# Top-32 attention with relative bias, plus a feed-forward layer on quantised weights

A Trainium2 kernel in raw Bass, and a series of changes to it. Each change is traced through the code, then its result is given.

The first phase walks 8 batches in two chunks each: the Sync engine loads a chunk into `xa[u]`, the Vector engine normalises it, the Tensor engine projects it, and the Scalar and Vector engines split q and k into three bf16 parts in `parts[z]`, using `rest` for the remainder. After `a_done` reaches 5, a software pipeline runs 64 bodies of four periods, one group of four score tiles per period. For each group the Scalar engine copies scores out of PSUM, the Vector engine finds the 32nd largest value in `thresholds`, and `check` runs `full_search` on the tiles whose flag is set. The Scalar engine then takes exponentials, the Pool engine masks them, and the Tensor engine transposes them and multiplies by v. Raw semaphores, most with running counts, order the work, including dependent instructions on one engine.

## The inputs

The reference program's inputs, by name, type and shape:

~~~text
L0_attn_x: float32 [8, 1024, 256]
L0_attn_Wq: float32 [256, 256]
L0_attn_bq: float32 [256]
L0_attn_Wk: float32 [256, 256]
L0_attn_bk: float32 [256]
L0_attn_Wv: float32 [256, 256]
L0_attn_bv: float32 [256]
L0_attn_Wo: float32 [256, 256]
L0_attn_bo: float32 [256]
L0_attn_head_gates: float32 [16]
L0_attn_rel_bias: float32 [255, 16]
L0_ffn_k0: bool [512, 1024]
L0_ffn_k1: bool [1024, 1024]
L0_ffn_k2: bool [1024, 256]
L0_ffn_s0: float32 []
L0_ffn_s1: float32 []
L0_ffn_s2: float32 []
~~~

## The kernel

This version passes the check below. Parts that the changes do not touch are left out, as marked.

~~~python
from contextlib import ExitStack
import concourse.bass as bass
from concourse import mybir
ALU = mybir.AluOpType
ACT = mybir.ActivationFunctionType
AX = mybir.AxisListType
F32 = mybir.dt.float32
BF16 = mybir.dt.bfloat16
I32 = mybir.dt.int32
U8 = mybir.dt.uint8
P = 128
B, T, C = 8, 1024, 256
H, D = 16, 16
MAX_POS = 128
NREL = 2 * MAX_POS - 1
TOPK = 32
HID = 1024
KT = C // P
HT = HID // P
QT = T // P
TILES = B * T // P
PER = 4
GROUPS = B * H * QT // PER
BODIES = B * H // 2
LAG_O = H
NCH = 16
CH = T // NCH
CAND = NCH * 8
VC = D + 1
LOW = -3.0e38
EPS = 1e-5
HALF_ULP = 2.0 ** -24 * (1 + 2.0 ** -20)
TINY = 1e-38
BAND = 5 * P
GLEN = 768
PAIRS = ((0, 0), (1, 0), (2, 0), (0, 1), (1, 1), (0, 2))
ROWS = D * len(PAIRS)
R_LEFT, R_RIGHT = ROWS + 3, ROWS + 9
FB_STEPS = 8
N_FF, N_FFO = 9, 11
def build(nc, x, wq, wk, wv, wo, bq, bk, bv, bo, gates, relb, k0, k1, k2, s0, s1, s2, out):
    x_t = x.rearrange("b (n p) c -> (b n) p c", p=P)
    out_t = out.rearrange("b (n p) c -> (b n) p c", p=P)
    q_d = nc.dram_tensor("q_parts", (B * H, 3, D, T), BF16).ap()
    k_d = nc.dram_tensor("k_parts", (B * H, 3, D, T), BF16).ap()
    v_d = nc.dram_tensor("v_rows", (B * H, P, QT, VC), F32).ap()
    xt_d = nc.dram_tensor("xn_cols", (TILES, P, KT * P), F32).ap()
    g_d = nc.dram_tensor("bias_line", (H, 3, GLEN), BF16).ap()
    c_d = nc.dram_tensor("bias_const", (H, 9, T), BF16).ap()
    y_d = nc.dram_tensor("ffn_rows", (TILES, P, C), F32).ap()
    with ExitStack() as ctx:
        def sb(name, shape, dt):
            return ctx.enter_context(nc.sbuf_tensor(name, shape, dt))
        def sem(name):
            return ctx.enter_context(nc.semaphore(name))
        ps_s = ctx.enter_context(nc.psum_tensor("ps_s", [P, 2, T], F32))
        ps_t = ctx.enter_context(nc.psum_tensor("ps_t", [P, T], F32))
        ps_o = ctx.enter_context(nc.psum_tensor("ps_o", [P, 512], F32))
        ps_f = ctx.enter_context(nc.psum_tensor("ps_f", [P, 512], F32))
# ... lines 60 to 82 left out
        probs_t = sb("probs_t", [P, QT, PER * P], F32)
        cand = sb("cand", [P, 2, CAND], F32)
        best = sb("best", [P, 2, TOPK], F32)
        neg_t = sb("neg_t", [P, 8], F32)
        neg_m = sb("neg_m", [P, 8], F32)
        abs_t = sb("abs_t", [P, 2], F32)
        abs_t2 = sb("abs_t2", [P, 2], F32)
        counts = sb("counts", [P, 8], F32)
# ... lines 91 to 109 left out
        o_row = sb("o_row", [P, C], F32)
        xa = [scores[:, u, :].rearrange("p (j c) -> p j c", j=4) for u in range(2)]
        xn = scores[:, 2, :].rearrange("p (j c) -> p j c", j=4)
        xnt = [scores[:, 3 + u, :].rearrange("p (j k q) -> p j k q", j=4, k=KT) for u in range(2)]
# ... lines 114 to 118 left out
        w_k = hid[:, KT * C:2 * KT * C].rearrange("p (k n) -> p k n", k=KT)
        w_v = hid_t[:, 0:4, :].rearrange("p a q -> p (a q)").rearrange("p (k n) -> p k n", k=KT)
        v_tmp = probs[:, 3, :].rearrange("p (j c) -> p j c", j=4)
        flat_pt = probs_t[:, :, :].rearrange("p a t -> p (a t)")
        k1_u = flat_pt[:, 0:2048].bitcast(U8).rearrange("p (k n) -> p k n", k=HT)
        k0_u = flat_pt[:, 2048:3072].bitcast(U8).rearrange("p (k n) -> p k n", k=4)
        k2_u = flat_pt[:, 3072:3584].bitcast(U8).rearrange("p (k n) -> p k n", k=HT)
        flat_at = attn[:, :, :].rearrange("p a t -> p (a t)")
        v_out = flat_at[:, 0:H * 4 * VC].rearrange("p (h j c) -> p h j c", h=H, j=4)
        line = flat_at[0:H, 1100:1100 + GLEN]
        line_r = flat_at[0:H, 1900:1900 + GLEN]
        line_p = flat_at[0:H, 2700:2700 + 3 * GLEN // 2].bitcast(BF16).rearrange("p (r v) -> p r v", r=3)
        const9 = flat_at[0:H, 4000:4000 + 9 * 128].bitcast(BF16).rearrange("p (r v) -> p r v", r=9)
        zeros = flat_at[0:H, 5200:5200 + 256]
        stats = sb("stats", [P, 4, 6], F32)
        mv = sb("mv", [P, 4, 2], F32)
        std = sb("std", [P, 4], F32)
        rstd = sb("rstd", [P, 4], F32)
        small_in = sem("small_in")
        proj_in = sem("proj_in")
        bits_in = sem("bits_in")
        pool_step = sem("pool_step")
        consts_set = sem("consts_set")
        line_step = sem("line_step")
        line_out = sem("line_out")
        w0_diff = sem("w0_diff")
        w_set = sem("w_set")
        xa_in = [sem(f"xa_in{u}") for u in range(2)]
        xa_free = sem("xa_free")
        mv_set = sem("mv_set")
        std_set = sem("std_set")
        rstd_set = sem("rstd_set")
        xn_set = sem("xn_set")
        xnt_ps = sem("xnt_ps")
        xnt_set = sem("xnt_set")
        proj_ps = sem("proj_ps")
        vproj_ps = sem("vproj_ps")
        full_set = sem("full_set")
        part1_set = sem("part1_set")
        rest_set = sem("rest_set")
        part2_set = sem("part2_set")
        part3_set = sem("part3_set")
        vtmp_set = sem("vtmp_set")
        vout_set = sem("vout_set")
        xnt_out = sem("xnt_out")
        parts_out = [sem(f"parts_out{z}") for z in range(2)]
        vout_out = sem("vout_out")
        a_done = sem("a_done")
        qk_in = [sem(f"qk_in{b}") for b in range(2)]
        bias_in = sem("bias_in")
        v_in = [sem(f"v_in{b}") for b in range(2)]
        x_in = sem("x_in")
        y_in_s = sem("y_in_s")
        score_ps = sem("score_ps")
        score_set = sem("score_set")
        went_on = sem("went_on")
        top_step = sem("top_step")
        ln_step = sem("ln_step")
        thresh_set = sem("thresh_set")
        sign_set = sem("sign_set")
        flag_set = sem("flag_set")
        flag_ps = sem("flag_ps")
        flag_read = sem("flag_read")
        full_step = sem("full_step")
        signs_final = sem("signs_final")
        exp_set = sem("exp_set")
        masked = sem("masked")
        trans_ps = sem("trans_ps")
        trans_set = sem("trans_set")
        pv_ps = sem("pv_ps")
        pv_set = sem("pv_set")
        pvt_ps = sem("pvt_ps")
        osum_set = sem("osum_set")
        orz_set = sem("orz_set")
        attn_set = sem("attn_set")
        ff_ps = sem("ff_ps")
        ff_set = sem("ff_set")
        xb_set = sem("xb_set")
        y_set = sem("y_set")
        y_out = sem("y_out")
        arow_set = sem("arow_set")
        o_set = sem("o_set")
        o_out = sem("o_out")
        def ff_base(i, with_o):
            return i * N_FFO + (N_FF - N_FFO) * LAG_O if with_o else i * N_FF
        FF_TAIL = ff_base(BODIES, True) - 2 * (BODIES - LAG_O)
        def group(i, p, lag):
            return (i, p - lag) if p >= lag else (i - 1, p - lag + 4)
        def steps(i, p, first, tail):
            if tail:
                return False, p < 1, p < 2, p < 3
            return True, not first or p >= 1, not first or p >= 2, not first or p >= 3
        def whole(eng, body, tail):
            body(0, True, False)
            with eng.Fori(1, LAG_O) as i:
                body(i, False, False)
            with eng.Fori(LAG_O, BODIES) as i:
                body(i, False, True)
            tail()
        def store_chunk(sp, i, u):
            n = 2 * i + u
            sp.wait_ge(xnt_set, n + 1)
            sp.dma_start(xt_d[bass.ds(8 * i + 4 * u, 4)].rearrange("j p c -> p j c"),
                         xnt[u].rearrange("p j k q -> p j (k q)")).then_inc(xnt_out, 16)
            for z, dram in ((0, q_d), (1, k_d)):
                sp.wait_ge(part3_set, 2 * n + z + 1)
                for m in range(2):
                    for r in range(3):
                        sp.dma_start(dram[bass.ds(16 * i + 8 * m, 8), r, :, 512 * u:512 * (u + 1)],
                                     parts[z][:, r, m, :]).then_inc(parts_out[z], 16)
            sp.wait_ge(vout_set, n + 1)
            sp.dma_start(v_d[bass.ds(16 * i, H), :, 4 * u:4 * u + 4, :].rearrange("h p j c -> p h (j c)"),
                         v_out.rearrange("p h j c -> p h (j c)")).then_inc(vout_out, 16)
        block = ctx.enter_context(nc.Block())
        @block.sync
        def _(sp):
            for dst, src in ((line[:, 129:129 + NREL], relb), (line[:, 129 + NREL:129 + 2 * NREL], relb),
                             (qk_b[:, 0:2], bq), (qk_b[:, 2:4], bk),
                             (bv_r[:, :], bass.AP(bv.tensor, bv.offset, [[0, P], [1, C]])),
                             (bo_r[:, :], bass.AP(bo.tensor, bo.offset, [[0, P], [1, C]])),
                             (gate_r[:, :], bass.AP(gates.tensor, gates.offset, [[0, P], [1, H]])),
                             (s_r[:, 0:1], bass.AP(s0.tensor, s0.offset, [[0, P], [1, 1]])),
                             (s_r[:, 1:2], bass.AP(s1.tensor, s1.offset, [[0, P], [1, 1]])),
                             (s_r[:, 2:3], bass.AP(s2.tensor, s2.offset, [[0, P], [1, 1]]))):
                sp.dma_start(dst, src).then_inc(small_in, 16)
            for dst, src in ((w_q, wq), (w_k, wk), (w_v, wv), (w_o[:, :, :], wo)):
                sp.dma_start(dst, src.rearrange("(k p) n -> p k n", p=P)).then_inc(proj_in, 16)
            def load_chunk(i, u):
                sp.dma_start(xa[u], x_t[bass.ds(8 * i + 4 * u, 4)].rearrange("j p c -> p j c")
                             ).then_inc(xa_in[u], 16)
            load_chunk(0, 0)
            load_chunk(0, 1)
            with sp.Fori(0, B - 1) as i:
                for u in range(2):
                    sp.wait_ge(xa_free, 2 * i + u + 1)
                    load_chunk(i + 1, u)
                    store_chunk(sp, i, u)
            for u in range(2):
                store_chunk(sp, B - 1, u)
            for dst, src in ((k0_u, k0), (k1_u, k1), (k2_u, k2)):
                sp.dma_start(dst, src.rearrange("(k p) n -> p k n", p=P)).then_inc(bits_in, 16)
            sp.wait_ge(line_step, 9)
            sp.dma_start(g_d, line_p).then_inc(line_out, 16)
            for z in range(4):
                sp.dma_start(c_d[:, :, 256 * z:256 * (z + 1)], const9).then_inc(line_out, 16)
            sp.wait_ge(line_out, 80)
            sp.wait_ge(xnt_out, 16 * 2 * B)
            for z in range(2):
                sp.wait_ge(parts_out[z], 96 * 2 * B)
            sp.wait_ge(vout_out, 16 * 2 * B)
            sp.sem_inc(a_done, 1)
            sp.wait_ge(a_done, 5)
            def load_qk(i, b):
                bh = (i // H) * 2 * H + (i % H) + b * H
                qs, ks = q_d[bass.ds(bh, 1)], k_d[bass.ds(bh, 1)]
                def rep(a, part, n):
                    s = a[:, part]
                    return bass.AP(s.tensor, s.offset, [[0, n], [T, D], [1, T]])
                for dst, src in ((q_hat[b][0:48, :], qs[0]), (q_hat[b][48:80, :], qs[0, 0:2]),
                                 (q_hat[b][80:96, :], qs[0, 0]),
                                 (k_hat[b][0:48, :], rep(ks, 0, 3)), (k_hat[b][48:80, :], rep(ks, 1, 2)),
                                 (k_hat[b][80:96, :], ks[0, 2]),
                                 (k_hat[b][ROWS:R_RIGHT, :], c_d[bass.ds(i % H, 1)][0])):
                    sp.dma_start(dst, src).then_inc(qk_in[b], 16)
            def load_v(i, b):
                bh = (i // H) * 2 * H + (i % H) + b * H
                sp.dma_start(v_hat[b][:, 0:QT * VC], v_d[bass.ds(bh, 1)][0].rearrange("p a c -> p (a c)")
                             ).then_inc(v_in[b], 16)
            def body(i, first, with_o, first_o=False):
# ... lines 288 to 301 left out
                if not first:
                    sp.wait_ge(y_set, i)
                    sp.dma_start(y_d[bass.ds(i - 1, 1)][0], y_row[:, :]).then_inc(y_out, 16)
                if with_o:
# ... lines 306 to 320 left out
            with sp.Fori(LAG_O + 1, BODIES) as i:
                body(i, False, True)
            sp.wait_ge(y_set, BODIES)
            sp.dma_start(y_d[BODIES - 1], y_row[:, :]).then_inc(y_out, 16)
            sp.wait_ge(o_set, BODIES - LAG_O)
# ... lines 326 to 334 left out
        def _(pe):
# ... lines 336 to 364 left out
            pe.wait_ge(full_set, 4 * B)
            pe.sem_inc(a_done, 1)
            pe.wait_ge(a_done, 5)
            def score_tile(i, p, j, first):
# ... lines 369 to 371 left out
                for half in range(2):
                    lo, hi = 4 * half, 4 * half + 4
                    regions = ((R_LEFT, lo, min(hi, iq - 3)),
                               (ROWS, max(lo, iq - 3), min(hi, iq + 2)),
                               (R_RIGHT, max(lo, iq + 2), hi))
                    regions = [r for r in regions if r[1] < r[2]]
                    band = [r for r in regions if r[0] == ROWS]
# ... lines 379 to 389 left out
            def pv(i, p):
                b = p // 2
                pe.wait_ge(trans_set, 16 * i + 4 * p + 4)
                pe.wait_ge(v_in[b], 16 * i + 16)
                pe.wait_ge(orz_set, 4 * i + p)
                for kb in range(QT):
                    s = kb % 4
                    mm = pe.matmul(ps_o[32 * s:32 * s + 32, :], v_hat[b][:, kb * VC:kb * VC + 32],
                                   probs_t[:, kb, :], start=(kb < 4), stop=(kb >= 4),
                                   skip_group_check=True)
                mm.then_inc(pv_ps, 1)
            def pv_rows(i, p):
                pe.wait_ge(pv_set, 4 * i + p + 1)
                for j in range(PER):
                    mm = pe.transpose(ps_o[:, j * P:(j + 1) * P], o_cols[:, j * P:(j + 1) * P], ident[:, :])
                mm.then_inc(pvt_ps, 1)
            def flag_sum(i, p):
                pe.wait_ge(flag_set, 4 * i + p + 1)
                pe.wait_ge(trans_set, 16 * i + 4 * p)
                pe.matmul(ps_t[0:1, 0:5], ones[:, :], flags[:, :], start=True, stop=True).then_inc(flag_ps, 1)
            def trans_tile(i, p, j):
                t = 16 * i + 4 * p + j
                pe.wait_ge(masked, t + 1)
                if j == 0:
                    pe.wait_ge(flag_read, 4 * i + p + 1)
                else:
                    pe.wait_ge(trans_set, t)
                for kb in range(QT):
                    mm = pe.transpose(ps_t[:, kb * P:(kb + 1) * P], probs[:, j, kb * P:(kb + 1) * P],
                                      ident[:, :])
                mm.then_inc(trans_ps, 1)
# ... lines 421 to 495 left out
            def body(i, first, with_o):
                for p in range(4):
                    period(i, p, first=first, with_o=with_o)
            def tail():
                for p in range(3):
                    period(BODIES, p, tail=True)
                with pe.Fori(BODIES - LAG_O, BODIES) as n:
                    pe.wait_ge(arow_set, n + 1)
                    base = 2 * n + FF_TAIL - 9
                    ff_stage(base, 9)
                    ff_stage(base, 10)
# ... lines 507 to 509 left out
        def _(act):
# ... lines 511 to 513 left out
            with act.Fori(0, B) as i:
                for u in range(2):
# ... lines 516 to 522 left out
                    for z, ps in ((0, ps_s[:, 1, :]), (1, ps_t[:, :])):
                        act.wait_ge(proj_ps, 2 * n + z + 1)
                        act.wait_ge(rest_set, 2 * n)
                        for m in range(2):
                            ins = act.activation(full[z][:, 512 * m:512 * (m + 1)],
                                                 ps[:, 512 * m:512 * (m + 1)], ACT.Identity,
                                                 bias=(bq4 if z == 0 else qk_b)[:, 2 * z + m:2 * z + m + 1],
                                                 scale=0.25 if z == 0 else 1.0)
                        ins.then_inc(full_set, 1)
                        act.wait_ge(full_set, 2 * n + z + 1)
                        act.wait_ge(parts_out[z], 96 * n)
                        act.copy(parts[z][:, 0].rearrange("p m t -> p (m t)"), full[z]
                                 ).then_inc(part1_set, 1)
                        act.wait_ge(rest_set, 2 * n + z + 1)
                        act.copy(parts[z][:, 1].rearrange("p m t -> p (m t)"), rest).then_inc(part2_set, 1)
            act.wait_ge(part2_set, 4 * B)
            act.sem_inc(a_done, 1)
            act.wait_ge(a_done, 5)
            def sign(i, p, j):
                slot = 4 * (p % 2) + j
                if j % 2 == 0:
                    act.wait_ge(thresh_set, 8 * i + 2 * p + j // 2 + 1)
                act.activation(signs[:, slot, :], scores[:, slot, :], ACT.Sign,
                               bias=neg_t[:, slot:slot + 1], accum_out=counts[:, slot:slot + 1]
                               ).then_inc(sign_set, 1)
            def flag_rows(i, p):
                act.wait_ge(sign_set, 16 * i + 4 * p + 4)
                act.activation(flags[:, 0:4], counts[:, 4 * (p % 2):4 * (p % 2) + 4], ACT.Relu, scale=2.0,
                               bias=flag_b[:, :], accum_out=flags[:, 4:5]).then_inc(flag_set, 1)
            def flag_ints(i, p, g0):
                act.wait_ge(flag_ps, 4 * i + p + 1)
                if not g0:
                    act.wait_ge(signs_final, 4 * i + p)
                act.copy(flags_i[:, :], ps_t[0:1, 0:5]).then_inc(flag_read, 1)
            def exp(i, p, j, g0):
                slot = 4 * (p % 2) + j
                if not g0:
                    act.wait_ge(trans_ps, 16 * i + 4 * p + j - 3)
                act.activation(probs[:, j, :], scores[:, slot, :], ACT.Exp, bias=neg_m[:, slot:slot + 1]
                               ).then_inc(exp_set, 1)
            def copy_scores(i, p, j, early):
                act.wait_ge(score_ps, 16 * i + 4 * p + j + 1)
                if j == 0 and not early:
                    act.wait_ge(signs_final, 4 * i + p - 1)
                    act.wait_ge(exp_set, 16 * i + 4 * p - 4)
                act.copy(scores[:, 4 * (p % 2) + j, :], ps_s[:, j % 2, :]).then_inc(score_set, 1)
            def copy_trans(i, p, j, g0):
                act.wait_ge(trans_ps, 16 * i + 4 * p + j + 1)
                if j == 0 and not g0:
                    act.wait_ge(pv_ps, 4 * i + p)
                act.activation(probs_t[:, :, j * P:(j + 1) * P],
                               ps_t[:, :].rearrange("p (k q) -> p k q", k=QT), ACT.Relu
                               ).then_inc(trans_set, 1)
            def copy_pv(i, p, g0):
                act.wait_ge(pv_ps, 4 * i + p + 1)
                if not g0:
                    act.wait_ge(pvt_ps, 4 * i + p)
                act.copy(o_cols[:, :], ps_o[:, :]).then_inc(pv_set, 1)
            def ff_copy(base, k, i=None):
                act.wait_ge(ff_ps, base + k + 1)
                if k in (0, 1, 4, 5):
                    ins = act.activation(hid[:, 512 * (k % 4):512 * (k % 4 + 1)], ps_f[:, :], ACT.Relu)
                elif k in (2, 3, 6, 7):
                    ins = act.copy(hid_t[:, 4 * (k % 2):4 * (k % 2) + 4, :].rearrange("p k q -> p (k q)"),
                                   ps_f[:, :])
                elif k == 8:
                    act.wait_ge(y_set, i)
                    ins = act.copy(f_out[:, :], ps_f[:, 0:C])
                elif k == 9:
                    ins = act.copy(a_col[:, :, :].rearrange("p k q -> p (k q)"), ps_f[:, 0:C])
                else:
                    act.wait_ge(o_set, i)
                    ins = act.copy(p_out[:, :], ps_f[:, 0:C])
                ins.then_inc(ff_set, 1)
            def period(i, p, first=False, tail=False, with_o=False):
                do_s, do_t, do_m, do_v = steps(i, p, first, tail)
# ... lines 599 to 641 left out
            def body(i, first, with_o):
                for p in range(4):
                    period(i, p, first=first, with_o=with_o)
            def tail():
                for p in range(3):
                    period(BODIES, p, tail=True)
                with act.Fori(BODIES - LAG_O, BODIES) as n:
                    base = 2 * n + FF_TAIL - 9
                    ff_copy(base, 9)
                    ff_copy(base, 10, n)
            whole(act, body, tail)
        @block.vector
        def _(dve):
            dve.wait_ge(small_in, 160)
            dve.wait_ge(consts_set, 1)
            dve.tensor_scalar(line[:, 0:129], zeros[:, 0:129], line[:, 129:130], None, ALU.add)
            dve.tensor_scalar(line[:, 639:GLEN], zeros[:, 0:GLEN - 639], line[:, 638:639], None, ALU.add
                              ).then_inc(line_step, 1)
            dve.wait_ge(line_step, 1)
            dve.tensor_copy(line_p[:, 0], line).then_inc(line_step, 1)
            dve.wait_ge(line_step, 2)
            dve.tensor_tensor(line_r, line, line_p[:, 0], ALU.subtract).then_inc(line_step, 1)
            dve.wait_ge(line_step, 3)
            dve.tensor_copy(line_p[:, 1], line_r).then_inc(line_step, 1)
            dve.wait_ge(line_step, 4)
            dve.tensor_tensor(line_p[:, 2], line_r, line_p[:, 1], ALU.subtract).then_inc(line_step, 1)
            dve.wait_ge(line_step, 5)
            for r in range(3):
                dve.tensor_scalar(const9[:, r], zeros, line_p[:, r, 0:1], None, ALU.add)
                dve.tensor_scalar(const9[:, 3 + r], zeros, line_p[:, r, 0:1], None, ALU.subtract)
                ins = dve.tensor_scalar(const9[:, 6 + r], zeros, line_p[:, r, GLEN - 1:GLEN], None, ALU.add)
            ins.then_inc(line_step, 4)
            with dve.Fori(0, B) as i:
                for u in range(2):
                    n = 2 * i + u
                    dve.sem_clear(ln_step)
                    dve.wait_ge(xa_in[u], 16 * i + 16)
                    for j in range(4):
                        ins = dve.bn_stats(stats[:, j, :], xa[u][:, j, :])
                    ins.then_inc(ln_step, 1)
                    dve.wait_ge(ln_step, 1)
                    for j in range(4):
                        ins = dve.bn_aggr(mv[:, j, :], stats[:, j, :])
                    ins.then_inc(mv_set, 1)
                    dve.wait_ge(std_set, n + 1)
                    dve.reciprocal(rstd[:, :], std[:, :]).then_inc(rstd_set, 1)
                    dve.wait_ge(rstd_set, n + 1)
                    dve.wait_ge(xnt_ps, n)
                    for j in range(4):
                        ins = dve.tensor_scalar(xn[:, j, :], xa[u][:, j, :], mv[:, j, 0:1],
                                                rstd[:, j:j + 1], ALU.subtract, ALU.mult)
                    ins.then_inc(xn_set, 1)
                    dve.wait_ge(xn_set, n + 1)
                    dve.sem_inc(xa_free, 1)
                    for z in range(2):
                        dve.wait_ge(part1_set, 2 * n + z + 1)
                        dve.wait_ge(part3_set, 2 * n + z)
                        dve.tensor_tensor(rest, full[z], parts[z][:, 0].rearrange("p m t -> p (m t)"),
                                          ALU.subtract).then_inc(rest_set, 1)
                        dve.wait_ge(vproj_ps, 2 * n + z + 1)
                        dve.wait_ge(vout_set, n)
                        dve.tensor_tensor(v_tmp[:, 2 * z:2 * z + 2, :],
                                          (ps_f if z else ps_o)[:, :].rearrange("p (j c) -> p j c", j=2),
                                          bv_r[:, :].rearrange("p (o c) -> p o c", o=1).to_broadcast([P, 2, C]),
                                          ALU.add).then_inc(vtmp_set, 1)
                        dve.wait_ge(part2_set, 2 * n + z + 1)
                        dve.tensor_tensor(parts[z][:, 2].rearrange("p m t -> p (m t)"), rest,
                                          parts[z][:, 1].rearrange("p m t -> p (m t)"), ALU.subtract
                                          ).then_inc(part3_set, 1)
            dve.wait_ge(bits_in, 48)
            dve.tensor_tensor(w_0[:, :, :], k0_u[:, 0:2], k0_u[:, 2:4], ALU.subtract).then_inc(w0_diff, 1)
            dve.wait_ge(w0_diff, 1)
            dve.wait_ge(part3_set, 4 * B)
            dve.sem_inc(a_done, 1)
            dve.wait_ge(a_done, 5)
            def thresholds(i, p, x2):
                slots = [4 * (p % 2) + 2 * x2 + y for y in range(2)]
                dve.wait_ge(score_set, 16 * i + 4 * p + 2 * x2 + 2)
                dve.wait_ge(thresh_set, 8 * i + 2 * p + x2)
                dve.sem_inc(went_on, 1)
                dve.sem_clear(top_step)
                for y, slot in enumerate(slots):
                    row = scores[:, slot, :].rearrange("p (a c e) -> p c a e", c=NCH, e=2)
                    for c in range(NCH):
                        ins = dve.max(cand[:, y, 8 * c:8 * c + 8], row[:, c])
                    ins.then_inc(top_step, 1)
                done = 2
                for r in range(TOPK // 8):
                    for y in range(2):
                        dve.wait_ge(top_step, done - 1)
                        dve.max(best[:, y, 8 * r:8 * r + 8], cand[:, y, :]).then_inc(top_step, 1)
                        done += 1
                    if r < TOPK // 8 - 1:
                        for y in range(2):
                            dve.wait_ge(top_step, done - 1)
                            dve.match_replace(cand[:, y, :], best[:, y, 8 * r:8 * r + 8], cand[:, y, :], LOW
                                              ).then_inc(top_step, 1)
                            done += 1
                s = slots[0]
                dve.wait_ge(top_step, done)
                dve.tensor_scalar(neg_m[:, s:s + 2], best[:, :, 0], -1.0, None, ALU.mult)
                last = best[:, :, TOPK - 1]
                dve.tensor_scalar(abs_t[:, :], last, HALF_ULP, TINY, ALU.mult, ALU.max).then_inc(top_step, 1)
                dve.wait_ge(top_step, done + 1)
                dve.scalar_tensor_tensor(out=abs_t2[:, :], in0=last, scalar=-HALF_ULP, in1=abs_t[:, :],
                                         op0=ALU.mult, op1=ALU.max).then_inc(top_step, 1)
                dve.wait_ge(top_step, done + 2)
                dve.tensor_tensor(neg_t[:, s:s + 2], abs_t2[:, :], last, ALU.subtract).then_inc(thresh_set, 1)
            def full_search(i, p, j):
                slot = 4 * (p % 2) + j
                src = scores[:, slot, :]
                done = 16 * FB_STEPS * i + FB_STEPS * (4 * p + j)
                for r in range(TOPK // 8):
                    dve.max(best_f[:, 8 * r:8 * r + 8], src).then_inc(full_step, 1)
                    done = done + 1
                    dve.wait_ge(full_step, done)
                    dve.sem_inc(went_on, 1)
                    if r < TOPK // 8 - 1:
                        dve.match_replace(work[:, :], best_f[:, 8 * r:8 * r + 8], src, LOW
                                          ).then_inc(full_step, 1)
                        done = done + 1
                        dve.wait_ge(full_step, done)
                        dve.sem_inc(went_on, 1)
                        src = work[:, :]
                dve.tensor_scalar(signs[:, slot, :], scores[:, slot, :], best_f[:, TOPK - 1:TOPK], None,
                                  ALU.is_ge).then_inc(full_step, 1)
            def check(i, p):
                dve.wait_ge(flag_read, 4 * i + p + 1)
                dve.sem_inc(went_on, 1)
                total = dve.value_load(flags_i[0:1, 4:5], min_val=0, max_val=1 << 22)
                with dve.If(total > 0):
                    for j in range(PER):
                        one = dve.value_load(flags_i[0:1, j:j + 1], min_val=0, max_val=1 << 22)
                        with dve.If(one > 0):
                            full_search(i, p, j)
                        with dve.Else():
                            dve.sem_inc(full_step, FB_STEPS)
                with dve.Else():
                    dve.sem_inc(full_step, PER * FB_STEPS)
                dve.wait_ge(full_step, FB_STEPS * (16 * i + 4 * p + 4))
                dve.sem_inc(signs_final, 1)
            def normalise(i, p, g0):
                dve.wait_ge(pvt_ps, 4 * i + p + 1)
                if not g0:
                    dve.wait_ge(attn_set, 4 * i + p)
                dve.tensor_reduce(o_sum[:, :, :],
                                  ps_o[:, :].rearrange("p (j s c) -> p j s c", j=PER, s=4)[:, :, :, 0:VC]
                                  .rearrange("p j s c -> p j c s"), AX.X, ALU.add).then_inc(osum_set, 1)
                dve.wait_ge(osum_set, 4 * i + p + 1)
                dve.reciprocal(o_rz[:, :], o_sum[:, :, D]).then_inc(orz_set, 1)
            def period(i, p, first=False, tail=False, with_o=False):
                _, do_t, do_m, do_v = steps(i, p, first, tail)
                if do_t:
                    thresholds(*group(i, p, 1), 0)
                if do_v:
                    normalise(*group(i, p, 3), first and p == 3)
                if do_m:
                    check(*group(i, p, 2))
                if do_t:
                    thresholds(*group(i, p, 1), 1)
            def body(i, first, with_o):
                for p in range(4):
                    period(i, p, first=first, with_o=with_o)
            def tail():
                for p in range(3):
                    period(BODIES, p, tail=True)
            whole(dve, body, tail)
        @block.gpsimd
        def _(pool):
# ... lines 811 to 825 left out
            pool.wait_ge(pool_step, 3)
            pool.sem_inc(consts_set, 1)
            pool.wait_ge(small_in, 160)
            for c, (s, f) in enumerate(((0, 4.0), (1, 4.0), (1, -2.0), (2, 2.0), (2, -1.0))):
                ins = pool.tensor_scalar(s_m[:, c:c + 1], s_r[:, s:s + 1], f, None, ALU.mult)
            ins.then_inc(pool_step, 1)
            with pool.Fori(0, B) as i:
                for u in range(2):
# ... lines 834 to 836 left out
                    for j in range(4):
                        ins = pool.tensor_tensor(
                            v_out[:, :, j, 0:D], v_tmp[:, j, :].rearrange("p (h d) -> p h d", h=H),
                            gate_r[:, :].rearrange("p (h o) -> p h o", o=1).to_broadcast([P, H, D]), ALU.mult)
                    ins.then_inc(vout_set, 1)
            pool.wait_ge(vout_set, 2 * B)
            pool.wait_ge(bits_in, 48)
            pool.wait_ge(pool_step, 4)
            pool.tensor_scalar(w_1[:, :, :], k1_u, s_m[:, 1:2], s_m[:, 2:3], ALU.mult, ALU.add)
            pool.tensor_scalar(w_2[:, :, :], k2_u, s_m[:, 3:4], s_m[:, 4:5], ALU.mult, ALU.add
                               ).then_inc(pool_step, 1)
            pool.wait_ge(w0_diff, 1)
            pool.tensor_scalar(w_0[:, :, :], w_0[:, :, :], s_m[:, 0:1], None, ALU.mult).then_inc(pool_step, 1)
            pool.wait_ge(pool_step, 6)
            pool.sem_inc(w_set, 1)
            pool.sem_inc(a_done, 1)
            pool.wait_ge(a_done, 5)
            def mask(i, p, j):
                slot = 4 * (p % 2) + j
                if j == 0:
                    pool.wait_ge(signs_final, 4 * i + p + 1)
                pool.wait_ge(exp_set, 16 * i + 4 * p + j + 1)
                pool.tensor_tensor(probs[:, j, :], probs[:, j, :], signs[:, slot, :], ALU.mult
                                   ).then_inc(masked, 1)
            def attn_rows(i, p):
                pool.wait_ge(orz_set, 4 * i + p + 1)
                tile = ((i // H) % 2) * H + 4 * p
                pool.tensor_tensor(attn[:, bass.ds(tile, PER), bass.ds((i % H) * D, D)], o_sum[:, :, 0:D],
                                   o_rz[:, :].rearrange("p (j o) -> p j o", o=1).to_broadcast([P, PER, D]),
                                   ALU.mult).then_inc(attn_set, 1)
            def take_row(n, groups):
                pool.wait_ge(attn_set, groups)
                pool.tensor_copy(a_row[:, :], attn[:, bass.ds(n % (2 * H), 1), :].rearrange("p o c -> p (o c)")
                                 ).then_inc(arow_set, 1)
            def out_row(n, evacuated):
                pool.wait_ge(ff_set, evacuated)
                pool.wait_ge(y_in_s, 16 * n + 16)
                pool.wait_ge(o_out, 16 * n)
                pool.tensor_tensor(o_row[:, :], p_out[:, :], y_in[:, :], ALU.add).then_inc(o_set, 1)
            def period(i, p, first=False, tail=False, with_o=False):
                do_s, _, do_m, do_v = steps(i, p, first, tail)
                base = ff_base(i, with_o)
                if do_v:
                    attn_rows(*group(i, p, 3))
                if do_s and p == 0:
                    pool.wait_ge(x_in, 32 * i + 32)
                    pool.wait_ge(y_set, i)
                    pool.tensor_tensor(xb[:, :], x_row[:, :], bo_r[:, :], ALU.add).then_inc(xb_set, 1)
                if do_m:
                    for j in range(PER):
                        mask(*group(i, p, 2), j)
                if do_s and p == 2 and with_o:
                    take_row(i - LAG_O, 4 * i)
                if do_s and p == 3:
                    pool.wait_ge(ff_set, base + N_FF)
                    pool.wait_ge(xb_set, i + 1)
                    pool.wait_ge(y_out, 16 * i)
                    pool.tensor_tensor(y_row[:, :], f_out[:, :], xb[:, :], ALU.add).then_inc(y_set, 1)
                    if with_o:
                        out_row(i - LAG_O, base + N_FFO)
            def body(i, first, with_o):
                for p in range(4):
                    period(i, p, first=first, with_o=with_o)
            def tail():
                for p in range(3):
                    period(BODIES, p, tail=True)
                with pool.Fori(BODIES - LAG_O, BODIES) as n:
                    take_row(n, GROUPS)
                    out_row(n, 2 * n + FF_TAIL + 2)
            whole(pool, body, tail)
def kernel(L0_attn_x, L0_attn_Wq, L0_attn_bq, L0_attn_Wk, L0_attn_bk, L0_attn_Wv, L0_attn_bv, L0_attn_Wo,
           L0_attn_bo, L0_attn_head_gates, L0_attn_rel_bias, L0_ffn_k0, L0_ffn_k1, L0_ffn_k2,
           L0_ffn_s0, L0_ffn_s1, L0_ffn_s2):
    import numpy as np
    import concourse.bacc as bacc
    from concourse.bass_utils import run_bass_kernel_spmd
    def lay(a):
        return np.ascontiguousarray(np.asarray(a))
# ... lines 915 to 926 left out
    aps = {n: nc.dram_tensor(f"in_{n}", a.shape, mybir.dt.from_np(a.dtype), kind="ExternalInput").ap()
           for n, a in arrays.items()}
    out = nc.dram_tensor("out", (B, T, C), F32, kind="ExternalOutput").ap()
# ... lines 930 to 933 left out
~~~

## The check

Each version is built for the chip and then run in the instruction-level simulator with its race detector on. The run must end, and the outputs must be finite and agree with the reference within bounds. A version can fail by a data race (a PSUM bank conflict among them), a semaphore race, a deadlock, NaN or inf, wrong values, a read of memory that it has not written, or a refusal by the build. The simulator fills memory that was never written with NaN and refuses most reads of bytes that still belong to an earlier tile.

## Change 1, to the kernel above

~~~diff
--- before.py
+++ after.py
@@ -143,7 +143,7 @@
         line_out = sem("line_out")
         w0_diff = sem("w0_diff")
         w_set = sem("w_set")
-        xa_in = [sem(f"xa_in{u}") for u in range(2)]
+        xa_in = sem("xa_in")
         xa_free = sem("xa_free")
         mv_set = sem("mv_set")
         std_set = sem("std_set")
@@ -172,8 +172,7 @@
         score_ps = sem("score_ps")
         score_set = sem("score_set")
         went_on = sem("went_on")
-        top_step = sem("top_step")
-        ln_step = sem("ln_step")
+        abs_set = sem("abs_set")
         thresh_set = sem("thresh_set")
         sign_set = sem("sign_set")
         flag_set = sem("flag_set")
@@ -245,7 +244,7 @@
                 sp.dma_start(dst, src.rearrange("(k p) n -> p k n", p=P)).then_inc(proj_in, 16)
             def load_chunk(i, u):
                 sp.dma_start(xa[u], x_t[bass.ds(8 * i + 4 * u, 4)].rearrange("j p c -> p j c")
-                             ).then_inc(xa_in[u], 16)
+                             ).then_inc(xa_in, 16)
             load_chunk(0, 0)
             load_chunk(0, 1)
             with sp.Fori(0, B - 1) as i:
@@ -564,7 +563,6 @@
                 act.wait_ge(score_ps, 16 * i + 4 * p + j + 1)
                 if j == 0 and not early:
                     act.wait_ge(signs_final, 4 * i + p - 1)
-                    act.wait_ge(exp_set, 16 * i + 4 * p - 4)
                 act.copy(scores[:, 4 * (p % 2) + j, :], ps_s[:, j % 2, :]).then_inc(score_set, 1)
             def copy_trans(i, p, j, g0):
                 act.wait_ge(trans_ps, 16 * i + 4 * p + j + 1)
@@ -674,12 +672,9 @@
             with dve.Fori(0, B) as i:
                 for u in range(2):
                     n = 2 * i + u
-                    dve.sem_clear(ln_step)
-                    dve.wait_ge(xa_in[u], 16 * i + 16)
+                    dve.wait_ge(xa_in, 16 * n + 16)
                     for j in range(4):
-                        ins = dve.bn_stats(stats[:, j, :], xa[u][:, j, :])
-                    ins.then_inc(ln_step, 1)
-                    dve.wait_ge(ln_step, 1)
+                        dve.bn_stats(stats[:, j, :], xa[u][:, j, :])
                     for j in range(4):
                         ins = dve.bn_aggr(mv[:, j, :], stats[:, j, :])
                     ins.then_inc(mv_set, 1)
@@ -695,7 +690,7 @@
                     dve.sem_inc(xa_free, 1)
                     for z in range(2):
                         dve.wait_ge(part1_set, 2 * n + z + 1)
-                        dve.wait_ge(part3_set, 2 * n + z)
+                        dve.wait_ge(part2_set, 2 * n + z)
                         dve.tensor_tensor(rest, full[z], parts[z][:, 0].rearrange("p m t -> p (m t)"),
                                           ALU.subtract).then_inc(rest_set, 1)
                         dve.wait_ge(vproj_ps, 2 * n + z + 1)
@@ -717,35 +712,26 @@
             def thresholds(i, p, x2):
                 slots = [4 * (p % 2) + 2 * x2 + y for y in range(2)]
                 dve.wait_ge(score_set, 16 * i + 4 * p + 2 * x2 + 2)
-                dve.wait_ge(thresh_set, 8 * i + 2 * p + x2)
                 dve.sem_inc(went_on, 1)
-                dve.sem_clear(top_step)
                 for y, slot in enumerate(slots):
                     row = scores[:, slot, :].rearrange("p (a c e) -> p c a e", c=NCH, e=2)
                     for c in range(NCH):
-                        ins = dve.max(cand[:, y, 8 * c:8 * c + 8], row[:, c])
-                    ins.then_inc(top_step, 1)
-                done = 2
+                        dve.max(cand[:, y, 8 * c:8 * c + 8], row[:, c])
                 for r in range(TOPK // 8):
                     for y in range(2):
-                        dve.wait_ge(top_step, done - 1)
-                        dve.max(best[:, y, 8 * r:8 * r + 8], cand[:, y, :]).then_inc(top_step, 1)
-                        done += 1
+                        dve.max(best[:, y, 8 * r:8 * r + 8], cand[:, y, :])
                     if r < TOPK // 8 - 1:
                         for y in range(2):
-                            dve.wait_ge(top_step, done - 1)
-                            dve.match_replace(cand[:, y, :], best[:, y, 8 * r:8 * r + 8], cand[:, y, :], LOW
-                                              ).then_inc(top_step, 1)
-                            done += 1
+                            dve.match_replace(cand[:, y, :], best[:, y, 8 * r:8 * r + 8], cand[:, y, :], LOW)
                 s = slots[0]
-                dve.wait_ge(top_step, done)
                 dve.tensor_scalar(neg_m[:, s:s + 2], best[:, :, 0], -1.0, None, ALU.mult)
                 last = best[:, :, TOPK - 1]
-                dve.tensor_scalar(abs_t[:, :], last, HALF_ULP, TINY, ALU.mult, ALU.max).then_inc(top_step, 1)
-                dve.wait_ge(top_step, done + 1)
+                step = 16 * i + 4 * p + 2 * x2
+                dve.tensor_scalar(abs_t[:, :], last, HALF_ULP, TINY, ALU.mult, ALU.max).then_inc(abs_set, 1)
+                dve.wait_ge(abs_set, step + 1)
                 dve.scalar_tensor_tensor(out=abs_t2[:, :], in0=last, scalar=-HALF_ULP, in1=abs_t[:, :],
-                                         op0=ALU.mult, op1=ALU.max).then_inc(top_step, 1)
-                dve.wait_ge(top_step, done + 2)
+                                         op0=ALU.mult, op1=ALU.max).then_inc(abs_set, 1)
+                dve.wait_ge(abs_set, step + 2)
                 dve.tensor_tensor(neg_t[:, s:s + 2], abs_t2[:, :], last, ALU.subtract).then_inc(thresh_set, 1)
             def full_search(i, p, j):
                 slot = 4 * (p % 2) + j
@@ -880,7 +866,6 @@
                     attn_rows(*group(i, p, 3))
                 if do_s and p == 0:
                     pool.wait_ge(x_in, 32 * i + 32)
-                    pool.wait_ge(y_set, i)
                     pool.tensor_tensor(xb[:, :], x_row[:, :], bo_r[:, :], ALU.add).then_inc(xb_set, 1)
                 if do_m:
                     for j in range(PER):
~~~

The change merges the two xa_in semaphores, removes ln_step, top_step and most waits they served, adds abs_set, points the wait before rest is rewritten at part2_set, and drops one wait each on thresh_set, exp_set and y_set. Two things are to be checked: whether each xa_in count proves that its xa[u] chunk has landed, and whether dependent reads of cand and best in thresholds follow completed writes.

`load_chunk` now ends in `).then_inc(xa_in, 16)` for both values of `u`. The Sync engine calls `load_chunk(0, 0)` and `load_chunk(0, 1)` with no wait between, so two DMAs feed one count. At n = 0 the line `dve.wait_ge(xa_in, 16 * n + 16)` asks for 16. The Trainium skill, page "DMA: Bandwidth & Descriptors", states that the DMA engines of a transfer finish independently and each adds 1. Eight steps from each DMA make 16, and so does the second DMA alone. The count does not prove that `xa[0]` has landed, and `dve.bn_stats(stats[:, j, :], xa[u][:, j, :])` may read it too early.

In `thresholds`, `dve.max(cand[:, y, 8 * c:8 * c + 8], row[:, c])` writes `cand`, and the `dve.max` into `best` reads it with no increment or wait between. That is another fault. It is met later, because `thresholds` runs after `dve.wait_ge(a_done, 5)`, while the `xa_in` wait opens the first trip of the chunk loop. The semaphore race on `xa_in` comes first.

Verdict: it fails with a semaphore race.

Result: the version failed with a semaphore race.

~~~text
SemaphoreRace: DVE (I-3130) waits for semaphore $109 xa_in >= 16, which can be met by SP (I-66) (incremented it to 16) and also by SP (I-67) (incremented it to 32): on hardware the wait may pass after either.
~~~

## Change 2, to the kernel above

~~~diff
--- before.py
+++ after.py
@@ -143,7 +143,7 @@
         line_out = sem("line_out")
         w0_diff = sem("w0_diff")
         w_set = sem("w_set")
-        xa_in = [sem(f"xa_in{u}") for u in range(2)]
+        xa_in = sem("xa_in")
         xa_free = sem("xa_free")
         mv_set = sem("mv_set")
         std_set = sem("std_set")
@@ -172,8 +172,7 @@
         score_ps = sem("score_ps")
         score_set = sem("score_set")
         went_on = sem("went_on")
-        top_step = sem("top_step")
-        ln_step = sem("ln_step")
+        abs_set = sem("abs_set")
         thresh_set = sem("thresh_set")
         sign_set = sem("sign_set")
         flag_set = sem("flag_set")
@@ -245,7 +244,7 @@
                 sp.dma_start(dst, src.rearrange("(k p) n -> p k n", p=P)).then_inc(proj_in, 16)
             def load_chunk(i, u):
                 sp.dma_start(xa[u], x_t[bass.ds(8 * i + 4 * u, 4)].rearrange("j p c -> p j c")
-                             ).then_inc(xa_in[u], 16)
+                             ).then_inc(xa_in, 16)
             load_chunk(0, 0)
             load_chunk(0, 1)
             with sp.Fori(0, B - 1) as i:
@@ -674,12 +673,9 @@
             with dve.Fori(0, B) as i:
                 for u in range(2):
                     n = 2 * i + u
-                    dve.sem_clear(ln_step)
-                    dve.wait_ge(xa_in[u], 16 * i + 16)
+                    dve.wait_ge(xa_in, 16 * n + 16)
                     for j in range(4):
-                        ins = dve.bn_stats(stats[:, j, :], xa[u][:, j, :])
-                    ins.then_inc(ln_step, 1)
-                    dve.wait_ge(ln_step, 1)
+                        dve.bn_stats(stats[:, j, :], xa[u][:, j, :])
                     for j in range(4):
                         ins = dve.bn_aggr(mv[:, j, :], stats[:, j, :])
                     ins.then_inc(mv_set, 1)
@@ -695,7 +691,7 @@
                     dve.sem_inc(xa_free, 1)
                     for z in range(2):
                         dve.wait_ge(part1_set, 2 * n + z + 1)
-                        dve.wait_ge(part3_set, 2 * n + z)
+                        dve.wait_ge(part2_set, 2 * n + z)
                         dve.tensor_tensor(rest, full[z], parts[z][:, 0].rearrange("p m t -> p (m t)"),
                                           ALU.subtract).then_inc(rest_set, 1)
                         dve.wait_ge(vproj_ps, 2 * n + z + 1)
@@ -717,35 +713,26 @@
             def thresholds(i, p, x2):
                 slots = [4 * (p % 2) + 2 * x2 + y for y in range(2)]
                 dve.wait_ge(score_set, 16 * i + 4 * p + 2 * x2 + 2)
-                dve.wait_ge(thresh_set, 8 * i + 2 * p + x2)
                 dve.sem_inc(went_on, 1)
-                dve.sem_clear(top_step)
                 for y, slot in enumerate(slots):
                     row = scores[:, slot, :].rearrange("p (a c e) -> p c a e", c=NCH, e=2)
                     for c in range(NCH):
-                        ins = dve.max(cand[:, y, 8 * c:8 * c + 8], row[:, c])
-                    ins.then_inc(top_step, 1)
-                done = 2
+                        dve.max(cand[:, y, 8 * c:8 * c + 8], row[:, c])
                 for r in range(TOPK // 8):
                     for y in range(2):
-                        dve.wait_ge(top_step, done - 1)
-                        dve.max(best[:, y, 8 * r:8 * r + 8], cand[:, y, :]).then_inc(top_step, 1)
-                        done += 1
+                        dve.max(best[:, y, 8 * r:8 * r + 8], cand[:, y, :])
                     if r < TOPK // 8 - 1:
                         for y in range(2):
-                            dve.wait_ge(top_step, done - 1)
-                            dve.match_replace(cand[:, y, :], best[:, y, 8 * r:8 * r + 8], cand[:, y, :], LOW
-                                              ).then_inc(top_step, 1)
-                            done += 1
+                            dve.match_replace(cand[:, y, :], best[:, y, 8 * r:8 * r + 8], cand[:, y, :], LOW)
                 s = slots[0]
-                dve.wait_ge(top_step, done)
                 dve.tensor_scalar(neg_m[:, s:s + 2], best[:, :, 0], -1.0, None, ALU.mult)
                 last = best[:, :, TOPK - 1]
-                dve.tensor_scalar(abs_t[:, :], last, HALF_ULP, TINY, ALU.mult, ALU.max).then_inc(top_step, 1)
-                dve.wait_ge(top_step, done + 1)
+                step = 16 * i + 4 * p + 2 * x2
+                dve.tensor_scalar(abs_t[:, :], last, HALF_ULP, TINY, ALU.mult, ALU.max).then_inc(abs_set, 1)
+                dve.wait_ge(abs_set, step + 1)
                 dve.scalar_tensor_tensor(out=abs_t2[:, :], in0=last, scalar=-HALF_ULP, in1=abs_t[:, :],
-                                         op0=ALU.mult, op1=ALU.max).then_inc(top_step, 1)
-                dve.wait_ge(top_step, done + 2)
+                                         op0=ALU.mult, op1=ALU.max).then_inc(abs_set, 1)
+                dve.wait_ge(abs_set, step + 2)
                 dve.tensor_tensor(neg_t[:, s:s + 2], abs_t2[:, :], last, ALU.subtract).then_inc(thresh_set, 1)
             def full_search(i, p, j):
                 slot = 4 * (p % 2) + j
@@ -880,7 +867,6 @@
                     attn_rows(*group(i, p, 3))
                 if do_s and p == 0:
                     pool.wait_ge(x_in, 32 * i + 32)
-                    pool.wait_ge(y_set, i)
                     pool.tensor_tensor(xb[:, :], x_row[:, :], bo_r[:, :], ALU.add).then_inc(xb_set, 1)
                 if do_m:
                     for j in range(PER):
~~~

The change merges the two xa_in semaphores, removes ln_step, top_step and most waits they served, adds abs_set, points the wait before rest is rewritten at part2_set, and drops one wait each on thresh_set and y_set. Two things are to be checked: whether dependent reads of stats, cand and best follow completed writes, and whether each xa_in count proves that its xa[u] chunk has landed.

Four `dve.bn_stats(stats[:, j, :], xa[u][:, j, :])` calls now carry no increment, and `dve.bn_aggr(mv[:, j, :], stats[:, j, :])` follows with no wait. In `thresholds`, 32 `dve.max` calls fill `cand`, 8 fill `best` and 6 `dve.match_replace` calls rewrite `cand`, again without increments; `abs_set` is first raised after the last read of `cand`. No wait holds these reads until the writes they need have finished, which is a fault. Yet all of them stand in the Vector stream behind `dve.wait_ge(xa_in, 16 * n + 16)`, so that wait is met first.

At n = 0 it asks for 16. `load_chunk(0, 0)` and `load_chunk(0, 1)` are issued in a row before any `xa_free` wait, and each adds 16 to the same `xa_in`, so 32 increments are outstanding. A DMA adds its 16 in single steps as separate DMA engines finish, in no order between the two transfers. The value 16 can come from the first chunk, the second, or a mixture. The wait does not identify `xa[0]` as landed: a semaphore race on `xa_in`.

Verdict: it fails with a semaphore race.

Result: the version failed with a semaphore race.

~~~text
SemaphoreRace: DVE (I-3144) waits for semaphore $109 xa_in >= 16, which can be met by SP (I-66) (incremented it to 16) and also by SP (I-67) (incremented it to 32): on hardware the wait may pass after either.
~~~

## Change 3, to the kernel above

~~~diff
--- before.py
+++ after.py
@@ -717,7 +717,6 @@
             def thresholds(i, p, x2):
                 slots = [4 * (p % 2) + 2 * x2 + y for y in range(2)]
                 dve.wait_ge(score_set, 16 * i + 4 * p + 2 * x2 + 2)
-                dve.wait_ge(thresh_set, 8 * i + 2 * p + x2)
                 dve.sem_inc(went_on, 1)
                 dve.sem_clear(top_step)
                 for y, slot in enumerate(slots):
~~~

The change removes the wait on thresh_set near the start of thresholds, so a call no longer waits there for the previous call's write of neg_t. Two things are to be checked: whether every earlier top_step increment has landed before sem_clear(top_step), and whether the previous call's last instructions have read best and abs_t2 before this call overwrites them.

Each call raises `top_step` 18 times after clearing it: 2 from filling `cand`, 8 from `dve.max` into `best`, 6 from `match_replace`, 2 from `abs_t` and `abs_t2`. `done` ends at 16, so the previous call's `dve.wait_ge(top_step, done + 2)` asked for all 18. That wait stands ahead of this call's `dve.sem_clear(top_step)` in the same stream. The one instruction after it, the subtraction into `neg_t`, raises `thresh_set` only. No `top_step` increment is outstanding at the clear.

That subtraction reads `abs_t2` and `last`, which is `best[:, :, TOPK - 1]`. This call first writes `cand`, whose earlier readers were covered by the count of 16. Its first write of `best` waits for `top_step` 1, raised when the sixteenth `dve.max` completes. The Trainium skill, page "PSUM — Partial Sum Buffer", gives the Vector queue as strict FIFO, so the subtraction runs ahead of those sixteen and is covered by that completion. `abs_t2` is rewritten later still, behind count 17.

Verdict: it passes the check.

Result: the version passed the check.
